# A change to a kernel

A Trainium2 kernel in raw Bass. Each change is traced through the code before it is run; then its result is given, and at the end why.

## The inputs

From the reference program:

~~~python
kernel_name = 'mk_xattn_ffn_d4_seqx_r8_e30cd0'
~~~

The reference program's inputs, by name, type and shape:

~~~text
x: float32 [4, 256, 128]
ctx_1024: float32 [4, 1601, 128]
mask_SxS2_fk1: float32 [256, 1601]
mask_1x1xSxS2_ik0: int32 [1, 1, 256, 1601]
L0_xattn_Wq: float32 [128, 128]
L0_xattn_bq: float32 [128]
L0_xattn_Wk: float32 [128, 128]
L0_xattn_bk: float32 [128]
L0_xattn_Wv: float32 [128, 128]
L0_xattn_bv: float32 [128]
L0_xattn_Wo: float32 [128, 128]
L0_xattn_bo: float32 [128]
L0_ffn_w_gate: float32 [512, 128]
L0_ffn_w_up: float32 [512, 128]
L0_ffn_w_down: float32 [128, 512]
L1_xattn_Wk: float32 [128, 128]
L1_xattn_Wv: float32 [128, 128]
L1_xattn_bv: float32 [128]
L1_xattn_Wq: float32 [128, 128]
L1_xattn_bq: float32 [128]
L1_xattn_Wo: float32 [128, 128]
L1_xattn_bo: float32 [128]
L1_ffn_ln1_w: float32 [128]
L1_ffn_ln1_b: float32 [128]
L1_ffn_w_qkv: float32 [128, 384]
L1_ffn_w_proj: float32 [128, 128]
L1_ffn_ln2_w: float32 [128]
L1_ffn_ln2_b: float32 [128]
L1_ffn_gate_w: float32 [128, 8]
L1_ffn_gate_b: float32 [8]
L1_ffn_w1: float32 [8, 128, 512]
L1_ffn_w2: float32 [8, 512, 128]
L2_xattn_w_q: float32 [128, 1024]
L2_xattn_w_k: float32 [128, 1024]
L2_xattn_w_v: float32 [128, 1024]
L2_xattn_w_o: float32 [1024, 128]
L2_ffn_clip_x: float32 [1]
L2_ffn_clip_down: float32 [1]
L2_ffn_w_gate: float32 [352, 128]
L2_ffn_w_up: float32 [352, 128]
L2_ffn_w_down: float32 [128, 352]
L3_xattn_Wq: float32 [128, 128]
L3_xattn_bq: float32 [128]
L3_xattn_Wk: float32 [128, 128]
L3_xattn_bk: float32 [128]
L3_xattn_Wv: float32 [128, 128]
L3_xattn_bv: float32 [128]
L3_xattn_Wo: float32 [128, 128]
L3_xattn_bo: float32 [128]
L3_ffn_U1: float32 [128, 32]
L3_ffn_V1: float32 [32, 512]
L3_ffn_b1: float32 [512]
L3_ffn_U2: float32 [512, 32]
L3_ffn_V2: float32 [32, 128]
L3_ffn_b2: float32 [128]
~~~

## The kernel

This version passes the check below. Parts that the changes do not touch are left out, as marked.

~~~python
from contextlib import ExitStack
import numpy as np
import concourse.bass as bass
from concourse import mybir
F32 = mybir.dt.float32
BF16 = mybir.dt.bfloat16
I32 = mybir.dt.int32
ALU = mybir.AluOpType
ACT = mybir.ActivationFunctionType
X = mybir.AxisListType.X
P = 128
D = 128
B, S, SC = 4, 256, 1601
TT = B * S // P
KT = (SC + P - 1) // P
SCP = KT * P
HEADS = 16
# ... lines 18 to 24 left out
EXPERTS, HID = 8, 512
VCOLS = 9
TWO_ONES = float(np.array([0x3F803F80], np.uint32).view(np.float32)[0])
MAX_ROW = 96
FF3, RANK = 512, 32
def pipelined(eng, total, unroll, lag, step, peel=1):
# ... lines 31 to 40 left out
    def __init__(self, eng, sem, per_step=0):
        self.eng, self.sem, self.per_step = eng, sem, per_step
# ... lines 43 to 51 left out
        self.nc, self.ctx, self.inp = nc, ctx, inp
# ... lines 53 to 57 left out
        self.ident = self.sb(ctx, "ident", [P, P], F32)
        self.identb = self.sb(ctx, "identb", [P, P], BF16)
        self.ones = self.sb(ctx, "ones", [P, P], F32)
        self.eps = self.sb(ctx, "eps", [P, 1], F32)
        self.bank = [ctx.enter_context(nc.psum_tensor(f"bank{i}", [P, 512], F32)) for i in range(4)]
        self.wide = [ctx.enter_context(nc.psum_tensor(f"wide{i}", [P, 1024], F32)) for i in range(2)]
        self.bank += [w[:, 512 * i:512 * (i + 1)] for w in self.wide for i in range(2)]
    def sb(self, ctx, name, shape, dt):
        return ctx.enter_context(self.nc.sbuf_tensor(name, shape, dt))
    def sem(self, name):
        self.sems.append(self.nc.alloc_semaphore(name=name))
        return self.sems[-1]
# ... lines 70 to 75 left out
    loaded, made = core.sem("start_loaded"), core.sem("start_made")
    with nc.Block() as block:
        @block.sync
        def _(sp):
            sp.dma_start(core.x[:, :, :], core.inp["x"].rearrange("(t p) d -> p t d", p=P)).then_inc(loaded, 16)
            sp.dma_start(core.ident[:, :], core.inp["ident"]).then_inc(loaded, 16)
            sp.wait_ge(loaded, 16 * 2)
        @block.vector
        def _(dve):
            dve.memset(core.ones[:, :], 1.0)
            dve.memset(core.eps[:, :], LN_EPS)
            dve.wait_ge(loaded, 16 * 2)
            dve.tensor_copy(core.identb[:, :], core.ident[:, :]).then_inc(made, 1)
            dve.wait_ge(made, 1)
def layernorm_stage(core, name, src, dst, dstT=None, affine=None, loads=()):
    nc = core.nc
    loaded, affine_in = core.sem(name + "_loaded"), core.sem(name + "_affine_in")
    chain, dev_ready, dev_done = core.sem(name + "_chain"), core.sem(name + "_var"), core.sem(name + "_std")
    normed, turned, copied = core.sem(name + "_normed"), core.sem(name + "_turned"), core.sem(name + "_copied")
# ... lines 95 to 101 left out
        block = ctx.enter_context(nc.Block())
        @block.sync
        def _(sp):
            n = 0
            if affine:
                for i in range(2):
                    sp.dma_start(wb[:, i, :], affine[i].partition_broadcast(P)).then_inc(affine_in, 16)
            for tile, dram in loads:
                sp.dma_start(tile, dram).then_inc(loaded, 16)
                n += 1
            if n:
                sp.wait_ge(loaded, 16 * n)
        @block.scalar
        def _(act):
            act.wait_ge(dev_ready, 1)
            act.activation(std[:, :], var[:, :], ACT.Sqrt).then_inc(dev_done, 1)
            if dstT is not None:
                act.wait_ge(turned, 1)
                act.activation(dstT[:, 0:512], core.bank[0][:, :], ACT.Copy).then_inc(copied, 1)
        @block.tensor
        def _(pe):
            if dstT is not None:
                for t in range(TT):
                    pe.wait_ge(normed, t + 1)
                    ins = pe.transpose(core.bank[t // 4][:, (t % 4) * P:(t % 4 + 1) * P], dst[:, t, :], core.ident[:, :])
                    if t % 4 == 3:
                        ins.then_inc(turned, 1)
# ... lines 129 to 172 left out
    part1, rest, part2, part3 = (core.sem(name + s) for s in ("_part1", "_rest", "_part2", "_part3"))
# ... lines 174 to 185 left out
        block = ctx.enter_context(nc.Block())
# ... lines 187 to 310 left out
def attention_stage(core, name, acc, wo, heads, dh, nk, load_operands, dmas, load_values, scores_rhs, lhs, vtile, mask):
    nc = core.nc
    units, kts = B * heads, (nk + P - 1) // P
    tiles = 2 * units
    UN = 8
    RING = UN // 2
    EXP, TURN, RECIP, PV, OUT, ACC = 1, 3, 3, 4, 5, 6
# ... lines 318 to 322 left out
    lanes = min(P // col_tile, kts)
    loaded = [core.sem(f"{name}_loaded{i}") for i in range(RING)]
    v_loaded = [core.sem(f"{name}_v_loaded{i}") for i in range(RING)]
# ... lines 326 to 328 left out
     acc_done, setup, passed) = (core.sem(f"{name}_{s}") for s in names)
# ... lines 330 to 334 left out
        prT = core.sb(ctx, name + "_prT", [P, 2, kts, P], F32)
        mx = core.sb(ctx, name + "_mx", [P, 2, nch], F32)
        nmx = core.sb(ctx, name + "_nmx", [P, 4], F32)
        tot = core.sb(ctx, name + "_tot", [P, 4], F32)
        rtot = core.sb(ctx, name + "_rtot", [P, 4], F32)
        u_sb = core.sb(ctx, name + "_u", [P, 2, P], F32)
        block = ctx.enter_context(nc.Block())
# ... lines 342 to 345 left out
        def place(u):
            return (u // heads, u % heads) if heads > 1 else (u, 0)
# ... lines 348 to 351 left out
        def _(sp):
            def step(v, k):
                u = RING * v + k
                if not isinstance(v, int) or v > 0:
                    sp.wait_ge(scores_ready, nch * (2 * u - 6))
                load_operands(sp, *place(u), k, loaded[k])
                if not isinstance(v, int) or v > 0:
                    sp.wait_ge(pv_done, 2 * u - 6)
                load_values(sp, *place(u), k, v_loaded[k])
            pipelined(sp, units, RING, 0, step)
# ... lines 362 to 491 left out
def turned_attention_stage(core, name, acc, wo, nk, ring, share, lags, load_operands, dmas, load_values, ks, qs, qx, vs, mask,
                           maskT):
    nc = core.nc
    ROWS, EXP, PV, OUT, ACC = lags
# ... lines 496 to 505 left out
    lanes = min(4, kts)
    per = npc // ng
    o_at, r_at = min(1, ng - 1), min(2, ng - 1)
    loaded = [core.sem(f"{name}_loaded{i}") for i in range(ring // share)]
    v_loaded = [core.sem(f"{name}_v_loaded{i}") for i in range(ring // share)]
# ... lines 511 to 513 left out
     u_out, wo_done, recip_done, acc_done, setup, passed) = (core.sem(f"{name}_{s}") for s in names)
# ... lines 515 to 521 left out
        prT = core.sb(ctx, name + "_prT", [P, 2, kts, S], F32)
        mx = core.sb(ctx, name + "_mx", [P, 2, 2, npc // 2], F32) if mask else None
        nmx = core.sb(ctx, name + "_nmx", [P, 2, 2], F32)
        rest = core.sb(ctx, name + "_rest", [P, 2], F32)
        zero = core.sb(ctx, name + "_zero", [P, 2], F32)
        parts = core.sb(ctx, name + "_parts", [P, 2, 2, 3], BF16)
        rtot = core.sb(ctx, name + "_rtot", [P, 2, 2], F32)
        u_sb = core.sb(ctx, name + "_u", [P, 2, S], F32)
        block = ctx.enter_context(nc.Block())
# ... lines 531 to 534 left out
        def place(v, k, lag):
            u = ring * v + k - lag
            if share == 1:
                return u // HEADS, u % HEADS
            return (k - lag) % B, ring // B * v + (k - lag) // B
        @block.sync
        def _(sp):
            def step(v, k):
                u = ring * v + share * k
                if not isinstance(v, int) or v > 0:
                    sp.wait_ge(turned_ready, ng * (u - ring + share))
                load_operands(sp, *place(v, share * k, 0), k, loaded[k])
                if not isinstance(v, int) or v > 0:
                    sp.wait_ge(pv_done, u - ring + share)
                load_values(sp, *place(v, share * k, 0), k, v_loaded[k])
            pipelined(sp, units // share, ring // share, 0, step)
# ... lines 551 to 721 left out
    spread, mixed, added = core.sem(name + "_spread"), core.sem(name + "_mixed"), core.sem(name + "_added")
# ... lines 723 to 725 left out
        block = ctx.enter_context(nc.Block())
        @block.tensor
        def _(pe):
            pe.wait_ge(spread, 1)
            pe.matmul(core.bank[0][:, 0:D], bvb[:, :], wo_t, start=True, stop=True).then_inc(mixed, 1)
        @block.vector
        def _(dve):
            dve.tensor_scalar(bvb[:, :], core.ones[:, :], bv, None, ALU.mult).then_inc(spread, 1)
            dve.wait_ge(mixed, 1)
            dve.tensor_tensor(row[:, :], core.bank[0][:, 0:D], bo, ALU.add).then_inc(added, 1)
            dve.wait_ge(added, 1)
            dve.tensor_tensor(acc[:, :, :], acc[:, :, :], row[:, :].unsqueeze(1).broadcast_to([P, TT, D]),
                              ALU.add).then_inc(added, 1)
            dve.wait_ge(added, 2)
# ... lines 740 to 759 left out
        block = ctx.enter_context(nc.Block())
# ... lines 761 to 818 left out
            def values(v, k):
                b = 2 * v + k
                first = isinstance(v, int) and b == 0
                pe.wait_ge(ctx_in[k], 16 * (v + 1))
                for kt in range(KT):
                    for c, (at, w) in enumerate(halves):
                        n = kt * nh + c
                        if not (first and n < 2):
                            pe.wait_ge(v_evac, KT * nh * b + n - 1)
                        pe.matmul(vbank[(KT * nh * k + n) % 2][:, 0:w], ctxb[:, k, kt * P:(kt + 1) * P],
                                  wv[:, at:at + w], start=True, stop=True).then_inc(v_ready, 1)
            pipelined(pe, B, 2, 0, values)
        @block.scalar
        def _(act):
            def queries(v, k):
                m = 2 * v + k
                if not isinstance(v, int) or v > 0:
                    act.wait_ge(qk_stored[k], 16 * v)
                for j in range(per):
                    for c in range(2):
                        act.wait_ge(qk_ready, 2 * per * m + 2 * j + c + 1)
                        act.activation(qk[:, k, j, c * 512:(c + 1) * 512], qkbank[c][:, :], ACT.Copy).then_inc(qk_evac, 1)
            over_blocks(act, queries)
        @block.vector
        def _(dve):
            def queries(v, k):
                m = 2 * v + k
                if not isinstance(v, int) or v > 0:
                    dve.wait_ge(qk_ready, 2 * per * (m - 1))
                for c in range(2):
                    dve.wait_ge(q_ready, 2 * m + c + 1)
                    dve.tensor_scalar(qb[:, k, c * 512:(c + 1) * 512], qbank[c][:, :], bq, scale,
                                      ALU.add, ALU.mult).then_inc(q_evac, 1)
            over_blocks(dve, queries)
            def values(v, k):
                b = 2 * v + k
                if not isinstance(v, int) or v > 0:
                    dve.wait_ge(v_stored[k], 16 * v)
                for kt in range(KT):
                    for c, (at, w) in enumerate(halves):
                        n = kt * nh + c
                        dve.wait_ge(v_ready, KT * nh * b + n + 1)
                        dve.tensor_copy(vb[:, k, at // dh:(at + w) // dh, kt * dh:(kt + 1) * dh],
                                        vbank[(KT * nh * k + n) % 2][:, 0:w].rearrange("p (h d) -> p h d", d=dh)
                                        ).then_inc(v_evac, 1)
            pipelined(dve, B, 2, 0, values)
# ... lines 865 to 870 left out
     added) = (core.sem("ffn0_" + s) for s in names)
# ... lines 872 to 890 left out
        block = ctx.enter_context(nc.Block())
# ... lines 892 to 1004 left out
    logits_ready, up_ready, gelu_done, down_ready, added = (core.sem("moe_" + s) for s in names)
# ... lines 1006 to 1014 left out
        block = ctx.enter_context(nc.Block())
# ... lines 1016 to 1021 left out
        def _(sp):
            def step(v, k):
                e = 2 * v + k
                if not isinstance(v, int) or v > 0:
                    sp.wait_ge(down_ready, 2 * (e - 1))
                sp.dma_start(w1b[:, k, :], w1[e]).then_inc(w_in[k], 16)
                sp.dma_start(w2b[:, k, :, :], w2[e]).then_inc(w_in[k], 16)
            pipelined(sp, EXPERTS, 2, 0, step)
# ... lines 1030 to 1057 left out
        def _(act):
            def step(v, k):
                i = 4 * v + k
                for c in range(4):
                    act.wait_ge(up_ready, 4 * i + c + 1)
                    if c == 0 and not early(v, k, 0, 2):
                        act.wait_ge(down_ready, i - 1)
                    act.activation(hid[:, k % 2, c, :], up_bank[c][:, :], ACT.Gelu_apprx_tanh).then_inc(gelu_done, 1)
            pipelined(act, steps, 4, 0, step)
# ... lines 1067 to 1105 left out
        sb = lambda n, shape, dt: core.sb(ctx, "ffn2_" + n, shape, dt)
# ... lines 1107 to 1126 left out
        block = ctx.enter_context(nc.Block())
        bank = core.bank
# ... lines 1129 to 1239 left out
    p_ready, p_out, h_ready, gelu_done, q_ready, q_out, o_ready, biased, added, stored = (core.sem("ffn3_" + s) for s in names)
# ... lines 1241 to 1245 left out
        block = ctx.enter_context(nc.Block())
        bank = core.bank
        half = lambda c: slice(c * 512, (c + 1) * 512)
# ... lines 1249 to 1271 left out
        def _(act):
            for c in range(2):
                for i in range(NC):
                    act.wait_ge(h_ready, NC * c + i + 1)
                    act.activation(hT[:, c, i, :], bank[2 + i][:, :], ACT.Gelu_apprx_tanh, bias=b1[:, i:i + 1]).then_inc(gelu_done, 1)
# ... lines 1277 to 1291 left out
        def _(sp):
            out = core.inp["out"].rearrange("(t p) d -> p t d", p=P)
            for c in range(2):
                sp.wait_ge(added, c + 1)
                sp.dma_start(out[:, 4 * c:4 * c + 4, :], core.x[:, 4 * c:4 * c + 4, :]).then_inc(stored, 16)
            sp.wait_ge(stored, 32)
def small_head_layer(core, name, acc, mask_tile, turned, from_ctx, qkv_w, worep, qk_bias, v_bias, wo_t, bo, late_loads=()):
# ... lines 1299 to 1302 left out
    k_parts = nc.dram_tensor(name + "_k_parts", (nb, HEADS, 3, 8, cols), BF16, kind="Internal").ap()
    q_stack = nc.dram_tensor(name + "_q_stack", (HEADS, 3, 3, 8, B * S), BF16, kind="Internal").ap()
    v_rows = nc.dram_tensor(name + "_v_rows", (nb, P, HEADS, cols // P * VCOLS), F32, kind="Internal").ap()
    STACK = 72
# ... lines 1307 to 1309 left out
    with ExitStack() as ctx:
        half = (share * nk + 1) // 2
        words = [core.sb(ctx, name + n, [P, slots * w], F32) for n, w in (("_ks", half), ("_qs", share * S // 2),
                                                                          ("_qx", share * S // 2))]
        ks, qs, qx = (w[:, :].bitcast(BF16).rearrange("p (s c) -> p s c", s=slots) for w in words)
        vs = core.sb(ctx, name + "_vs", [P, slots, share * kts, VCOLS], F32)
# ... lines 1316 to 1339 left out
        else:
            def cut(tile, k, n, start, size):
# ... lines 1342 to 1347 left out
def quad_attention_stage(core, name, acc, wot, load_operands, load_values, ks, qx, vs, mask, maskT):
    nc = core.nc
    UNITS, QUADS = B * HEADS, B * HEADS // 4
    RING, PRT, V_RING = 6, 6, 3
    TURN = 3
    half = (SC + 1) // 2
    PIECES = [(qt, at, min(half, SC - at)) for qt in range(2) for at in (0, half)]
# ... lines 1355 to 1360 left out
     recip_done, normed, mixed, mixed_out, out_ready, added, setup) = (core.sem(f"{name}_{s}") for s in names)
    loaded = [core.sem(f"{name}_loaded{i}") for i in range(RING)]
    v_loaded = [core.sem(f"{name}_v_loaded{i}") for i in range(V_RING)]
    S_WIDE, W_BANK, U_BANK, R_BANK = core.wide, core.bank[0:2], core.bank[2], core.bank[3]
    LAST = UNITS + TURN + 4
    with ExitStack() as ctx:
        junk = core.sb(ctx, name + "_junk", [P, 2, half], F32)
        prT = core.sb(ctx, name + "_prT", [P, PRT, KT, S], F32)
        mx = core.sb(ctx, name + "_mx", [P, 2, 2, 2, 2], F32)
        nmx = core.sb(ctx, name + "_nmx", [P, 2, 2, 2], F32)
        rest = core.sb(ctx, name + "_rest", [P, 2, 2], F32)
        zero = core.sb(ctx, name + "_zero", [P, 2, 2], F32)
        parts = core.sb(ctx, name + "_parts", [P, 2, 2, 2, 3], BF16)
        u_sb = core.sb(ctx, name + "_u", [P, S], F32)
        rtot = core.sb(ctx, name + "_rtot", [P, 2, 4], F32)
        heads_out = core.sb(ctx, name + "_heads", [P, 2, D], F32)
        outT = core.sb(ctx, name + "_outT", [P, S], F32)
        block = ctx.enter_context(nc.Block())
# ... lines 1379 to 1387 left out
        def _(sp):
            for u in range(UNITS):
                b, h = u // HEADS, u % HEADS
                if u >= RING:
                    sp.wait_ge(turned, NG * (u - RING + 1))
                load_operands(sp, b, h, u % RING, loaded[u % RING])
                if u % 4 == 0:
                    q = u // 4
                    if q >= V_RING:
                        sp.wait_ge(pv_done, q - V_RING + 1)
                    load_values(sp, b, h, q % V_RING, v_loaded[q % V_RING])
        @block.tensor
        def _(pe):
            def score_piece(s, n):
# ... lines 1402 to 1407 left out
                qt, at, w = PIECES[n]
# ... lines 1409 to 1413 left out
            def turned_group(s, g):
# ... lines 1415 to 1423 left out
                for j in range(m):
                    at, keys = (kt + j) * P, min(P, SC - (kt + j) * P)
# ... lines 1426 to 1429 left out
            def rows(s):
# ... lines 1431 to 1443 left out
            def values(s):
# ... lines 1445 to 1460 left out
            def turn_u(s):
                if quad_chunk(s) is None or quad_chunk(s)[1] != len(CHUNKS) - 1:
                    return
                q = quad_chunk(s)[0]
                pe.wait_ge(u_out, q + 1)
                for qt in range(2):
                    ins = pe.transpose(U_BANK[:, S + qt * P:S + (qt + 1) * P], u_sb[:, qt * P:(qt + 1) * P], core.ident[:, :])
                ins.then_inc(u_turned, 1)
            def mix(s):
                b = batch_end(s)
                if b is None:
                    return
                pe.wait_ge(normed, 4 * b + 4)
                p = min((s - 1) // 2, UNITS // 2)
                pe.wait_ge(rows_in, p)
                for qt in range(2):
                    ins = pe.transpose(R_BANK[:, qt * P:(qt + 1) * P], heads_out[:, qt, :], core.ident[:, :])
                ins.then_inc(mixed, 1)
            def output(s):
                b = batch_end(s)
                if b is None:
                    return
                pe.wait_ge(mixed_out, b + 1)
                for qt in range(2):
                    ins = pe.matmul(R_BANK[:, S + qt * P:S + (qt + 1) * P], outT[:, qt * P:(qt + 1) * P], wot,
                                    start=True, stop=True)
                ins.then_inc(out_ready, 1)
# ... lines 1488 to 1505 left out
        def _(act):
            def exponent(s, g):
# ... lines 1508 to 1512 left out
                keys = min(P, SC - kt * P)
# ... lines 1514 to 1520 left out
            for s in range(LAST):
                for g in range(NG):
# ... lines 1523 to 1529 left out
                    if g == 3 and pair_rows(s) is not None:
                        p = pair_rows(s)
                        at = 2 * p % RING
# ... lines 1533 to 1536 left out
                    if g == 3 and batch_end(s) is not None:
                        b = batch_end(s)
                        act.wait_ge(mixed, b + 1)
                        if b > 0:
                            act.wait_ge(out_ready, b)
                        act.activation(outT[:, :], R_BANK[:, 0:S], ACT.Copy).then_inc(mixed_out, 1)
        @block.gpsimd
        def _(pool):
            pool.memset(zero[:, :, :], 0.0).then_inc(cut, 1)
            pool.wait_ge(cut, 1)
            for p in range(UNITS // 2):
                c = p % 2
                high, mid, low = (parts[:, c, :, :, i] for i in range(3))
                pool.wait_ge(max_ready, p + 1)
                if p >= 2:
                    pool.wait_ge(rows_ready, p - 1)
                pool.tensor_tensor(high, nmx[:, c, :, :], zero[:, :, :], ALU.add).then_inc(cut, 1)
                pool.wait_ge(cut, 3 * p + 2)
                pool.tensor_tensor(rest[:, :, :], nmx[:, c, :, :], high, ALU.subtract).then_inc(cut, 1)
                pool.wait_ge(cut, 3 * p + 3)
                pool.tensor_tensor(mid, rest[:, :, :], zero[:, :, :], ALU.add).then_inc(cut, 1)
                pool.wait_ge(cut, 3 * p + 4)
                pool.tensor_tensor(low, rest[:, :, :], mid, ALU.subtract).then_inc(cut_done, 1)
        @block.vector
        def _(dve):
            dve.memset(prT[:, :, KT - 1, :], 0.0).then_inc(setup, 1)
            dve.memset(U_BANK[:, 0:S], 0.0).then_inc(setup, 1)
            def maximum(s, n):
# ... lines 1565 to 1567 left out
                qt, at, w = PIECES[n]
                dve.wait_ge(scored, 4 * s + n + 1)
                if e == 0 and n == 0 and p >= 2:
                    dve.wait_ge(max_ready, p - 1)
                dve.tensor_tensor_reduce(junk[:, n % 2, 0:w], S_WIDE[n % 2][:, 0:w], mask(qt, at, w), 1.0, LOWEST, ALU.add, ALU.max,
                                         mx[:, p % 2, qt, e, n % 2:n % 2 + 1]).then_inc(drained, 1)
                if e == 1 and n == 3:
                    dve.wait_ge(drained, 4 * s + 4)
                    if p >= 2:
                        dve.wait_ge(cut_done, p - 1)
                    dve.tensor_reduce(nmx[:, p % 2, :, :], mx[:, p % 2, :, :, :], X, ALU.max, negate=True).then_inc(max_ready, 1)
            def normalise(s):
# ... lines 1580 to 1582 left out
                lanes = U_BANK[:, S:2 * S].rearrange("p (t j c) -> p t j c", t=2, j=4)
                dve.wait_ge(u_turned, q + 1)
                if q % 4 == 0 and q > 0:
                    dve.wait_ge(mixed, q // 4)
                dve.reciprocal(rtot[:, :, :], lanes[:, :, :, 8]).then_inc(recip_done, 1)
                dve.wait_ge(recip_done, q + 1)
                out = heads_out[:, :, q % 4 * 32:(q % 4 + 1) * 32].rearrange("p t (j d) -> p t j d", j=4)
                dve.tensor_tensor(out, lanes[:, :, :, 0:8], rtot[:, :, :].unsqueeze(3).broadcast_to([P, 2, 4, 8]),
                                  ALU.mult).then_inc(normed, 1)
            for s in range(LAST):
# ... lines 1593 to 1597 left out
                if batch_end(s) is not None:
                    b = batch_end(s)
                    tiles = acc[:, 2 * b:2 * b + 2, :]
                    dve.wait_ge(out_ready, b + 1)
                    dve.tensor_tensor(tiles, tiles, R_BANK[:, S:2 * S].rearrange("p (t d) -> p t d", t=2),
                                      ALU.add).then_inc(added, 1)
            dve.wait_ge(added, B)
def masked_head_layer(core, name, acc, mask, maskT, qkv_w, qk_bias, v_bias, wot, bo):
    nc = core.nc
    k_parts = nc.dram_tensor(name + "_k_parts", (B, HEADS, 3, 8, SCP), BF16, kind="Internal").ap()
    q_stack = nc.dram_tensor(name + "_q_stack", (HEADS, 3, 3, 8, B * S), BF16, kind="Internal").ap()
    v_rows = nc.dram_tensor(name + "_v_rows", (B, P, HEADS, KT * VCOLS), F32, kind="Internal").ap()
    STACK, RING, V_RING = 72, 6, 3
    half = (SC + 1) // 2
    with ExitStack() as ctx:
        k_words = core.sb(ctx, name + "_ks", [P, RING * half], F32)
        q_words = core.sb(ctx, name + "_qx", [P, RING * S // 2], F32)
        ks = k_words[:, :].bitcast(BF16).rearrange("p (s c) -> p s c", s=RING)
        qx = q_words[:, :].bitcast(BF16).rearrange("p (s c) -> p s c", s=RING)
        vs = core.sb(ctx, name + "_vs", [P, V_RING, 4, KT * VCOLS], F32)
        def clear(pool, sem):
            spans = k_words[:, :].rearrange("p (r e c) -> p r e c", e=2, c=half)
            fills = [(k_words[64:P, :], 0.0), (spans[MAX_ROW:MAX_ROW + 6, :, 1, :], TWO_ONES),
                     (spans[MAX_ROW:MAX_ROW + 3, :, 1, :], 0.0), (spans[MAX_ROW:MAX_ROW + 3, :, 0, :], TWO_ONES),
                     (q_words[64:P, :], 0.0)]
            for n, (block, value) in enumerate(fills):
                pool.memset(block, value).then_inc(sem, 1)
                pool.wait_ge(sem, n + 1)
        split_project_stage(core, name + "_proj", qkv_w, qk_bias, 8.0 ** -0.5, True, k_parts, q_stack, v_rows, clear, [])
        bias_stage(core, name + "_bias", acc, v_bias, wot, bo)
        def load(sp, b, h, k, sem):
            keys = k_parts[b, h, :, :, 0:SC].rearrange("i d c -> (i d) c").unsqueeze(0).broadcast_to([3, 24, SC])
            sp.dma_start(ks[0:STACK, k, 0:SC], keys).then_inc(sem, 16)
            sp.dma_start(qx[0:STACK, k, :], q_stack[h, :, :, :, b * S:(b + 1) * S].rearrange("j i d c -> (j i d) c")).then_inc(sem, 16)
# ... lines 1632 to 1637 stand in the diff
    per = heads // blocks
    qk = nc.dram_tensor(name + "_qk", (blocks, P, per, B * S), F32, kind="Internal").ap()
    v_rows = nc.dram_tensor(name + "_v_rows", (B, P, heads, KT * dh), F32, kind="Internal").ap()
    wide_project_stage(core, name + "_proj", heads, dh, wq_blocks, wk_blocks, bq, float(dh) ** -0.5, wv, qk, v_rows)
    with ExitStack() as ctx:
        qs = core.sb(ctx, name + "_qs", [P, 4, S], F32)
        vs = core.sb(ctx, name + "_vs", [P, 4, KT, dh], F32)
        def load(sp, b, h, k, sem):
            m, j = (h // per, h % per) if per > 1 else (h, 0)
            sp.dma_start(qs[:, k, :], qk[m, :, j, bass.ds(b * S, S)]).then_inc(sem, 16)
        def load_values(sp, b, h, k, sem):
            sp.dma_start(vs[:, k, :, :], v_rows[b, :, h, :].rearrange("p (t d) -> p t d", d=dh)).then_inc(sem, 16)
        attention_stage(core, name + "_attn", acc, worep, heads, dh, SC, load, 1, load_values,
                        lambda k, b, at, w: core.ctxT[:, b, at:at + w],
                        lambda k, qt: qs[:, k, qt * P:(qt + 1) * P],
                        lambda k, kt: vs[:, k, kt, :], zeros)
def pair_layer(core, name, acc, wq, wk, wv, wo):
    nc = core.nc
    DH, GROUPS = 64, B * HEADS // 2
    STEPS, SPARE = 2 * GROUPS, KT * P - SC
    RING = core.bank[0:3]
    U_BANK, S_WIDE = core.bank[3], core.wide
    SLOTS = ("T0", "T1", "X0", "T2", "T3", "X1", "O", "T4", "T5", "X2", "T6", "X3")
    BY_ACT = {0, 1, 2, 3, 4, 7, 8, 10}
    names = ("scored", "drained", "max_ready", "exp_done", "item_ready", "freed_by_act", "freed_by_dve", "pv_done",
             "u_out", "recip_done", "added", "cleared")
    (scored, drained, max_ready, exp_done, item_ready, freed_by_act, freed_by_dve, pv_done, u_out, recip_done, added,
     cleared) = (core.sem(f"{name}_{s}") for s in names)
    def has(s, k):
        kind = SLOTS[k][0]
# ... lines 1668 to 1679 left out
    PIECES = [(0, 1024), (1024, SC - 1024)]
    def score_count(s, p, h):
        return 4 * s + 2 * p + h + 1
    with ExitStack() as ctx:
# ... lines 1684 to 1687 left out
        prT = core.sb(ctx, name + "_prT", [P, 2 * KT, P], F32)
        u_sb = core.sb(ctx, name + "_u", [P, 2, P], F32)
        zeros = core.sb(ctx, name + "_zeros", [P, 1024], F32)
        mx = core.sb(ctx, name + "_mx", [P, 2, 2, 2], F32)
        nmx = core.sb(ctx, name + "_nmx", [P, 2, 2], F32)
        tot = core.sb(ctx, name + "_tot", [P, 4, 2], F32)
        rtot = core.sb(ctx, name + "_rtot", [P, 2, 2], F32)
        block = ctx.enter_context(nc.Block())
        def place(s):
            g = s // 2
            return g // 8, g % 8, g % 2, s % 2
# ... lines 1699 to 1701 left out
        def _(pe):
            def bank_free(s, k):
# ... lines 1704 to 1710 left out
                if SLOTS[j] == "O":
                    pe.wait_ge(added, 2 * (before - 2) + 2)
# ... lines 1713 to 1716 left out
            def scores(s, p):
                _, _, slot, qt = place(s)
# ... lines 1719 to 1721 left out
                at, width = PIECES[p]
                for c in range(0, width, 512):
                    w = min(512, width - c)
                    for h in range(2):
                        if c == 0 and score_count(s, p, h) > 2:
                            pe.wait_ge(drained, score_count(s, p, h) - 2)
                        rows = slice(DH * h, DH * (h + 1))
# ... lines 1729 to 1760 left out
            def emit(s, k):
                if not has(s, k):
                    return
                kind, i = SLOTS[k][0], int(SLOTS[k][1:] or 0)
# ... lines 1765 to 1776 left out
            def values(s):
# ... lines 1778 to 1804 left out
        def take(eng, copy, scaled, s, k, freed):
            if not has(s, k):
                return
            kind, i = SLOTS[k][0], int(SLOTS[k][1:] or 0)
# ... lines 1809 to 1824 left out
        def _(act):
            copy = lambda out, src: act.activation(out, src, ACT.Copy)
            for s in range(-2, STEPS + 2):
                for k in (0, 1, 2, 3, 4, 7, 8, 10):
                    take(act, copy, None, s, k, freed_by_act)
                if 0 <= s < STEPS:
                    act.wait_ge(max_ready, s + 1)
                    for h in range(2):
                        if h == 0 and s >= 4:
                            act.wait_ge(recip_done, s - 3)
                        act.activation(sc[:, s % 2, h, 0:SC], sc[:, s % 2, h, 0:SC], ACT.Exp, bias=nmx[:, s % 2, h:h + 1],
                                       scale=1.0, accum_out=tot[:, s % 4, h:h + 1]).then_inc(exp_done, 1)
        @block.vector
        def _(dve):
# ... lines 1839 to 1842 left out
            def drain(s, p):
                at, w = PIECES[p]
                for h in range(2):
                    if p == 0 and h == 0 and s >= 2:
                        dve.wait_ge(item_ready, made[s - 1, 10])
                    dve.wait_ge(scored, score_count(s, p, h))
                    dve.tensor_tensor_reduce(sc[:, s % 2, h, at:at + w], S_WIDE[h][:, 0:w], zeros[:, 0:w], 1.0, LOWEST,
                                             ALU.add, ALU.max, mx[:, s % 2, h, p:p + 1]).then_inc(drained, 1)
            for s in range(-2, STEPS + 2):
                if 0 <= s < STEPS:
                    drain(s, 0)
                if 2 <= s <= STEPS + 1:
                    t = s - 2
                    dve.wait_ge(pv_done, t + 1)
                    dve.tensor_copy(u_sb[:, t % 2, :], U_BANK[:, 0:P]).then_inc(u_out, 1)
                take(dve, dve.tensor_copy, scaled, s, 5, freed_by_dve)
                if 2 <= s <= STEPS + 1:
                    t = s - 2
                    b, _, _, qt = place(t)
                    tile = acc[:, 2 * b + qt, :]
                    dve.wait_ge(exp_done, 2 * t + 2)
                    dve.reciprocal(rtot[:, t % 2, :], tot[:, t % 4, :]).then_inc(recip_done, 1)
                    dve.wait_ge(recip_done, t + 1)
                    dve.wait_ge(item_ready, made[s, 6])
                    dve.scalar_tensor_tensor(tile, U_BANK[:, P:2 * P], rtot[:, t % 2, 0:1], tile, ALU.mult,
                                             ALU.add).then_inc(added, 1)
                    dve.wait_ge(added, 2 * t + 1)
                    dve.scalar_tensor_tensor(tile, RING[6 % 3][:, 0:P], rtot[:, t % 2, 1:2], tile, ALU.mult,
                                             ALU.add).then_inc(added, 1)
                if 0 <= s < STEPS:
                    drain(s, 1)
                    dve.wait_ge(drained, score_count(s, 1, 1))
                    dve.tensor_reduce(nmx[:, s % 2, :], mx[:, s % 2, :, :], X, ALU.max, negate=True).then_inc(max_ready, 1)
                take(dve, dve.tensor_copy, scaled, s, 9, freed_by_dve)
                take(dve, dve.tensor_copy, scaled, s, 11, freed_by_dve)
            dve.wait_ge(added, 2 * STEPS)
# ... lines 1879 to 1882 left out
        def _(dve):
            dve.memset(tile, 0.0).then_inc(done, 1)
            dve.wait_ge(done, 1)
def build(nc, inp):
    with ExitStack() as top:
        core = Core(nc, top, inp)
        start_stage(core)
        with ExitStack() as ctx:
            sb = lambda n, shape, dt=F32: core.sb(ctx, n, shape, dt)
            w, worep, wot = sb("a0_w", [P, 3, D]), sb("a0_worep", [P, HEADS, D + 1]), sb("a0_wot", [P, D])
# ... lines 1893 to 1901 left out
                def _(dve):
                    dve.tensor_scalar(mask[:, :, :], mask[:, :, :], -1e9, None, ALU.mult).then_inc(scaled, 1)
                    dve.wait_ge(scaled, 1)
# ... lines 1905 to 1913 left out
        with ExitStack() as ctx:
            sb = lambda n, shape, dt=F32: core.sb(ctx, n, shape, dt)
            wv, wot, cols, bo = sb("a1_wv", [P, D]), sb("a1_wot", [P, 1, D]), sb("a1_cols", [P, 2]), sb("a1_bo", [P, D])
            zeros = sb("a1_zeros", [P, 512])
            layernorm_stage(core, "ln1a", core.x, core.xn, core.xnT, loads=[
                (wv[:, :], inp["a1_wv"]), (wot[:, 0, :], inp["a1_wot"]), (cols[:, :], inp["a1_cols"]),
                (bo[:, :], inp["a1_bo"].partition_broadcast(P))])
            zero_mask_stage(core, "a1_zeroed", zeros[:, :])
            bias_stage(core, "a1_bias", core.x, cols[:, 1:2], wot[:, 0, :], bo[:, :])
            wide_head_layer(core, "a1", core.x, 1, D, [inp["a1_wq"]], [inp["a1_wk"].unsqueeze(1)],
                            cols[:, 0:1], wv, wot, lambda qt, at, n: zeros[:, 0:n])
        core.end_layer()
        with ExitStack() as ctx:
            sb = lambda n, shape, dt=F32: core.sb(ctx, n, shape, dt)
            y = sb("f1_y", [P, TT, D])
# ... lines 1929 to 1940 stand in the diff
                (rank[:, :], inp["rank"].partition_broadcast(P))])
            moe_stage(core, y, core.xnT, inp["e1_w1"], inp["e1_w2"], gw[:, :], gb[:, :], rank[:, :])
        core.end_layer()
        with ExitStack() as ctx:
            sb = lambda n, shape, dt=F32: core.sb(ctx, n, shape, dt)
            wq, wk, wv = (sb("a2_" + n, [P, HEADS * 64]) for n in ("wq", "wk", "wv"))
            wo = sb("a2_wo", [P, HEADS // 2, D])
            layernorm_stage(core, "ln2a", core.x, core.xn, core.xnT, loads=[
                (wq[:, :], inp["a2_wq"]), (wk[:, :], inp["a2_wk"]), (wv[:, :], inp["a2_wv"]), (wo[:, :, :], inp["a2_wo"])])
            pair_layer(core, "a2", core.x, wq, wk, wv, wo)
        core.end_layer()
        with ExitStack() as ctx:
            sb = lambda n, shape, dt=F32: core.sb(ctx, n, shape, dt)
# ... lines 1954 to 1960 left out
        with ExitStack() as ctx:
            sb = lambda n, shape, dt=F32: core.sb(ctx, n, shape, dt)
            w, wot = sb("a3_w", [P, 3, D]), sb("a3_wot", [P, D])
# ... lines 1964 to 1976 left out
                    def _(dve):
                        dve.tensor_scalar(mask[:, :, :], seen[:, :, :], 0.0, MASKED, ALU.is_equal,
                                          ALU.mult).then_inc(scaled3, 1)
                        dve.tensor_scalar(maskT[:, :, :], seenT[:, :, :], 0.0, MASKED, ALU.is_equal,
                                          ALU.mult).then_inc(scaled3, 1)
                        dve.wait_ge(scaled3, 2)
# ... lines 1983 to 1993 left out
def lay_out(inputs):
# ... lines 1995 to 2004 left out
    def replicate(wo_rows, dh, sums=0):
        H = wo_rows.shape[0] // dh
        tile = max(dh, 32)
        out = np.zeros((P, H, D + sums), np.float32)
        for j in range(P // tile):
            if sums:
                out[j * tile + dh, :, D] = 1.0
            out[j * tile:j * tile + dh, :, :D] = wo_rows.reshape(H, dh, D).transpose(1, 0, 2)
        return out
    for n, pre in (("a0", "L0_xattn_"), ("a3", "L3_xattn_")):
        a[n + "_w"] = np.stack([g[pre + k].T for k in ("Wq", "Wk", "Wv")], 1)
        if n == "a0":
            a[n + "_worep"] = replicate(g[pre + "Wo"].T, 8, 1)
        a[n + "_wot"] = g[pre + "Wo"].T
        a[n + "_cols"] = np.stack([g[pre + k] for k in ("bq", "bk", "bv")], 1)
        a[n + "_bo"] = g[pre + "bo"]
    a["f0_w"] = np.stack([g["L0_ffn_w_gate"].T, g["L0_ffn_w_up"].T,
                          g["L0_ffn_w_down"].T.reshape(4, P, D).transpose(1, 0, 2).reshape(P, FF0)], 1)
    a["a1_wq"], a["a1_wk"], a["a1_wv"] = g["L1_xattn_Wq"].T, g["L1_xattn_Wk"], g["L1_xattn_Wv"].T
# ... lines 2024 to 2030 stand in the diff
    a["e1_w1"] = g["L1_ffn_w1"]
    a["e1_w2"] = g["L1_ffn_w2"].reshape(EXPERTS, 4, P, D).transpose(0, 2, 1, 3)
    a["a2_wq"], a["a2_wk"], a["a2_wv"] = g["L2_xattn_w_q"], g["L2_xattn_w_k"], g["L2_xattn_w_v"]
    a["a2_wo"] = g["L2_xattn_w_o"].reshape(HEADS // 2, P, D).transpose(1, 0, 2)
    gu = np.ones((2, 3 * P, D), np.float32)
    gu[0, :FF2], gu[1, :FF2] = g["L2_ffn_w_gate"], g["L2_ffn_w_up"]
    a["f2_wgu"] = gu.reshape(6, P, D).transpose(1, 0, 2)
    a["f2_wdn"] = g["L2_ffn_w_down"]
    a["f2_clip_x"], a["f2_clip_down"] = g["L2_ffn_clip_x"], g["L2_ffn_clip_down"]
    a["f3_u1"], a["f3_v1"] = g["L3_ffn_U1"], g["L3_ffn_V1"]
    a["f3_b1"] = g["L3_ffn_b1"].reshape(4, P).T
    a["f3_u2"] = g["L3_ffn_U2"].reshape(4, P, RANK).transpose(1, 0, 2)
    a["f3_v2"], a["f3_b2"] = g["L3_ffn_V2"], g["L3_ffn_b2"]
    return {k: np.ascontiguousarray(v) for k, v in a.items()}
def kernel(**inputs):
# ... lines 2046 to 2049 left out
    inp = {n: nc.dram_tensor("in_" + n, a.shape, mybir.dt.from_np(a.dtype), kind="ExternalInput").ap()
           for n, a in arrays.items()}
    inp["out"] = nc.dram_tensor("out_x", (B * S, D), F32, kind="ExternalOutput").ap()
# ... lines 2053 to 2055 left out
~~~

## The check

Each version is built for the chip and then run in the instruction-level simulator with its race detector on. The run must end, and the outputs must be finite and agree with the reference within bounds. A version can fail by a data race, a semaphore race, a deadlock, NaN or inf, wrong values, a read of memory that it has not written, or a refusal by the build. The simulator fills memory that was never written with NaN and refuses most reads of bytes that still belong to an earlier tile. The race detector takes semaphore waits and drains, with what follows from them, as order. Queue order serves between TensorE's matmuls and transposes, except in the row-tile case below; on another engine it does not order a compute instruction's write after an earlier compute instruction's read, whatever the distance. It also counts as data races, when nothing orders them, two engines on one PSUM bank and 32-partition quadrant, reads included; two matmuls from different row tiles of one tiling mode into one bank and quadrant; and two Pool instructions in which different Q7 cores both read or both write the same 16 partitions, the cores being counted from each operand's start partition. A wait on an engine's compute instruction covers its earlier compute instructions. Most reads of SBUF or PSUM bytes last written under another tensor's name are refused, padding included.

## Change 1, to the kernel above

~~~diff
--- before.py
+++ after.py
@@ -1632,6 +1632,220 @@
         def load_values(sp, b, h, k, sem):
             sp.dma_start(vs[:, k, :, :], v_rows[b, :, h:h + 4, :]).then_inc(sem, 16)
         quad_attention_stage(core, name + "_attn", acc, wot, load, load_values, ks, qx, vs, mask, maskT)
+def self_attention_layer(core, name, acc, qkv_w, zeros, wot):
+    nc = core.nc
+    UNITS, PAIRS, QUADS = B * HEADS, B * HEADS // 2, B * HEADS // 4
+    PER_BATCH, KTS = HEADS // 2, S // P
+    STACK, ROWS_AT, TURN, PV, OUT = 72, 2, 3, 6, 7
+    LAST = PER_BATCH * (B - 1) + 16
+    k_parts = nc.dram_tensor(name + "_k_parts", (1, HEADS, 3, 8, B * S), BF16, kind="Internal").ap()
+    q_stack = nc.dram_tensor(name + "_q_stack", (HEADS, 3, 3, 8, B * S), BF16, kind="Internal").ap()
+    v_rows = nc.dram_tensor(name + "_v_rows", (1, P, HEADS, B * KTS * VCOLS), F32, kind="Internal").ap()
+    names = ("scored", "max_ready", "cut", "cut_done", "rows_ready", "rows_in", "turned", "exp_done", "pv_done",
+             "u_out", "u_turned", "recip_done", "normed", "mixed", "mixed_out", "out_ready", "added", "setup")
+    with ExitStack() as ctx:
+        k_words = core.sb(ctx, name + "_ks", [P, HEADS * B * S // 2], F32)
+        q_words = core.sb(ctx, name + "_qx", [P, HEADS * B * S // 2], F32)
+        ks = k_words[:, :].bitcast(BF16).rearrange("p (h c) -> p h c", h=HEADS)
+        qx = q_words[:, :].bitcast(BF16).rearrange("p (h c) -> p h c", h=HEADS)
+        vs = core.sb(ctx, name + "_vs", [P, HEADS, B * KTS * VCOLS], F32)
+        half = B * S // 2
+        pads = [(words[STACK:MAX_ROW + 6, :].rearrange("p (h e c) -> p h e c", e=2, c=half)[:, :, e, :],
+                 core.inp["m1_pad"][i, :, e, :].unsqueeze(1).broadcast_to([MAX_ROW + 6 - STACK, HEADS // 2, half]))
+                for i, words in enumerate((k_words, q_words)) for e in range(2)]
+        split_project_stage(core, name + "_proj", qkv_w, zeros, 8.0 ** -0.5, False, k_parts, q_stack, v_rows,
+                            lambda pool, sem: None, pads)
+        (scored, max_ready, cut, cut_done, rows_ready, rows_in, turned, exp_done, pv_done, u_out, u_turned,
+         recip_done, normed, mixed, mixed_out, out_ready, added, setup) = (core.sem(f"{name}_{s}") for s in names)
+        loaded = [core.sem(f"{name}_loaded{i}") for i in range(PER_BATCH)]
+        v_loaded = core.sem(name + "_v_loaded")
+        S_WIDE, W_BANK, U_BANK, R_BANK = core.wide, core.bank[0:2], core.bank[2], core.bank[3]
+        prT = core.sb(ctx, name + "_prT", [P, 8, KTS, S], F32)
+        nmx = core.sb(ctx, name + "_nmx", [P, 2, 2, 2], F32)
+        rest = core.sb(ctx, name + "_rest", [P, 2, 2], F32)
+        zero = core.sb(ctx, name + "_zero", [P, 2, 2], F32)
+        parts = core.sb(ctx, name + "_parts", [P, 2, 2, 2, 3], BF16)
+        u_sb = core.sb(ctx, name + "_u", [P, S], F32)
+        rtot = core.sb(ctx, name + "_rtot", [P, 2, 4], F32)
+        heads_out = core.sb(ctx, name + "_heads", [P, 2, D], F32)
+        outT = core.sb(ctx, name + "_outT", [P, S], F32)
+        block = ctx.enter_context(nc.Block())
+        def place(p):
+            return p // PER_BATCH, 2 * (p % PER_BATCH)
+        def quad_at(t, lag):
+            q = (t - lag) // 2
+            return q if t >= lag and (t - lag) % 2 == 0 and q < QUADS else None
+        def batch_at(t, lag):
+            b = (t - lag) // PER_BATCH
+            return b if t >= lag and (t - lag) % PER_BATCH == 0 and b < B else None
+        @block.sync
+        def _(sp):
+            for i in range(PER_BATCH):
+                for h in (2 * i, 2 * i + 1):
+                    keys = k_parts[0, h, :, :, :].rearrange("i d c -> (i d) c").unsqueeze(0).broadcast_to([3, 24, B * S])
+                    sp.dma_start(ks[0:STACK, h, :], keys).then_inc(loaded[i], 16)
+                    sp.dma_start(qx[0:STACK, h, :], q_stack[h, :, :, :, :].rearrange("j i d c -> (j i d) c")).then_inc(loaded[i], 16)
+                if i == 0:
+                    sp.dma_start(vs[:, :, :], v_rows[0, :, :, :]).then_inc(v_loaded, 16)
+            sp.wait_ge(v_loaded, 16)
+        @block.tensor
+        def _(pe):
+            def scores(p):
+                b, h = place(p)
+                if p < PER_BATCH:
+                    pe.wait_ge(loaded[p], 64)
+                if p >= 2:
+                    pe.wait_ge(max_ready, p - 1)
+                for e in range(2):
+                    for qt in range(2):
+                        at = (2 * e + qt) * S
+                        ins = pe.matmul(S_WIDE[p % 2][:, at:at + S], qx[0:STACK, h + e, b * S + qt * P:b * S + (qt + 1) * P],
+                                        ks[0:STACK, h + e, b * S:(b + 1) * S], start=True, stop=True)
+                ins.then_inc(scored, 1)
+            def rows(t, p):
+                pe.wait_ge(cut_done, p + 1)
+                if p > 0:
+                    pe.wait_ge(rows_in, p)
+                if t >= 15:
+                    pe.wait_ge(added, min((t - 15) // PER_BATCH + 1, B))
+                for qt in range(2):
+                    ins = pe.matmul(R_BANK[MAX_ROW:MAX_ROW + 6, qt * P:(qt + 1) * P],
+                                    parts[:, p % 2, qt, :, :].rearrange("p e i -> p (e i)"), core.identb[:, :],
+                                    start=True, stop=True)
+                ins.then_inc(rows_ready, 1)
+            def turned_scores(p):
+                b, h = place(p)
+                pe.wait_ge(rows_in, p + 1)
+                for e in range(2):
+                    if p > 0:
+                        pe.wait_ge(exp_done, 2 * (p - 1) + e + 1)
+                    for kt in range(KTS):
+                        at = b * S + kt * P
+                        ins = pe.matmul(W_BANK[e][:, kt * S:(kt + 1) * S], ks[0:MAX_ROW + 6, h + e, at:at + P],
+                                        qx[0:MAX_ROW + 6, h + e, b * S:(b + 1) * S], start=True, stop=True)
+                    ins.then_inc(turned, 1)
+            def values(q):
+                b, h = place(2 * q)
+                if q == 0:
+                    pe.wait_ge(setup, 1)
+                    pe.wait_ge(v_loaded, 16)
+                else:
+                    pe.wait_ge(normed, q)
+                pe.wait_ge(exp_done, 4 * q + 4)
+                for kt in range(KTS):
+                    for j in range(4):
+                        ins = pe.matmul(U_BANK[32 * j:32 * j + VCOLS, 0:S],
+                                        vs[:, h + j, (KTS * b + kt) * VCOLS:(KTS * b + kt + 1) * VCOLS],
+                                        prT[:, (4 * q + j) % 8, kt, :], start=(kt == 0), stop=(kt == KTS - 1))
+                ins.then_inc(pv_done, 1)
+            def turn_u(q):
+                pe.wait_ge(u_out, q + 1)
+                for qt in range(2):
+                    ins = pe.transpose(U_BANK[:, S + qt * P:S + (qt + 1) * P], u_sb[:, qt * P:(qt + 1) * P], core.ident[:, :])
+                ins.then_inc(u_turned, 1)
+            def mix(t, b):
+                pe.wait_ge(normed, 4 * b + 4)
+                pe.wait_ge(rows_in, min(t - ROWS_AT, PAIRS - 1) + 1)
+                for qt in range(2):
+                    ins = pe.transpose(R_BANK[:, qt * P:(qt + 1) * P], heads_out[:, qt, :], core.ident[:, :])
+                ins.then_inc(mixed, 1)
+            def output(b):
+                pe.wait_ge(mixed_out, b + 1)
+                for qt in range(2):
+                    ins = pe.matmul(R_BANK[:, S + qt * P:S + (qt + 1) * P], outT[:, qt * P:(qt + 1) * P], wot,
+                                    start=True, stop=True)
+                ins.then_inc(out_ready, 1)
+            for t in range(LAST):
+                if t < PAIRS:
+                    scores(t)
+                if batch_at(t, 15) is not None:
+                    output(batch_at(t, 15))
+                if 0 <= t - ROWS_AT < PAIRS:
+                    rows(t, t - ROWS_AT)
+                if quad_at(t, PV) is not None:
+                    values(quad_at(t, PV))
+                if 0 <= t - TURN < PAIRS:
+                    turned_scores(t - TURN)
+                if quad_at(t, OUT) is not None:
+                    turn_u(quad_at(t, OUT))
+                if batch_at(t, 14) is not None:
+                    mix(t, batch_at(t, 14))
+        @block.scalar
+        def _(act):
+            for t in range(LAST):
+                if 0 <= t - ROWS_AT < PAIRS:
+                    p = t - ROWS_AT
+                    b, h = place(p)
+                    act.wait_ge(rows_ready, p + 1)
+                    act.activation(qx[MAX_ROW:MAX_ROW + 6, h:h + 2, b * S:(b + 1) * S],
+                                   R_BANK[MAX_ROW:MAX_ROW + 6, 0:S].unsqueeze(1).broadcast_to([6, 2, S]),
+                                   ACT.Copy).then_inc(rows_in, 1)
+                if quad_at(t, PV) is not None:
+                    q = quad_at(t, PV)
+                    act.wait_ge(pv_done, q + 1)
+                    if q > 0:
+                        act.wait_ge(u_turned, q)
+                    act.activation(u_sb[:, :], U_BANK[:, 0:S], ACT.Copy).then_inc(u_out, 1)
+                if 0 <= t - TURN < PAIRS:
+                    p = t - TURN
+                    for e in range(2):
+                        if e == 0 and p >= 4:
+                            act.wait_ge(pv_done, p // 2 - 1)
+                        act.wait_ge(turned, 2 * p + e + 1)
+                        act.activation(prT[:, (2 * p + e) % 8, :, :], W_BANK[e][:, :].rearrange("p (t q) -> p t q", q=S),
+                                       ACT.Exp).then_inc(exp_done, 1)
+                if batch_at(t, 14) is not None:
+                    b = batch_at(t, 14)
+                    act.wait_ge(mixed, b + 1)
+                    if b > 0:
+                        act.wait_ge(out_ready, b)
+                    act.activation(outT[:, :], R_BANK[:, 0:S], ACT.Copy).then_inc(mixed_out, 1)
+        @block.gpsimd
+        def _(pool):
+            pool.memset(zero[:, :, :], 0.0).then_inc(cut, 1)
+            pool.wait_ge(cut, 1)
+            for p in range(PAIRS):
+                c = p % 2
+                high, mid, low = (parts[:, c, :, :, i] for i in range(3))
+                pool.wait_ge(max_ready, p + 1)
+                if p >= 2:
+                    pool.wait_ge(rows_ready, p - 1)
+                pool.tensor_tensor(high, nmx[:, c, :, :], zero[:, :, :], ALU.add).then_inc(cut, 1)
+                pool.wait_ge(cut, 3 * p + 2)
+                pool.tensor_tensor(rest[:, :, :], nmx[:, c, :, :], high, ALU.subtract).then_inc(cut, 1)
+                pool.wait_ge(cut, 3 * p + 3)
+                pool.tensor_tensor(mid, rest[:, :, :], zero[:, :, :], ALU.add).then_inc(cut, 1)
+                pool.wait_ge(cut, 3 * p + 4)
+                pool.tensor_tensor(low, rest[:, :, :], mid, ALU.subtract).then_inc(cut_done, 1)
+        @block.vector
+        def _(dve):
+            dve.memset(U_BANK[:, 0:S], 0.0).then_inc(setup, 1)
+            for t in range(LAST):
+                if t < PAIRS:
+                    dve.wait_ge(scored, t + 1)
+                    if t >= 2:
+                        dve.wait_ge(cut_done, t - 1)
+                    dve.tensor_reduce(nmx[:, t % 2, :, :].rearrange("p t e -> p e t"),
+                                      S_WIDE[t % 2][:, :].rearrange("p (e t c) -> p e t c", e=2, t=2), X, ALU.max,
+                                      negate=True).then_inc(max_ready, 1)
+                if quad_at(t, OUT) is not None:
+                    q = quad_at(t, OUT)
+                    lanes = U_BANK[:, S:2 * S].rearrange("p (t j c) -> p t j c", t=2, j=4)
+                    dve.wait_ge(u_turned, q + 1)
+                    if q % 4 == 0 and q > 0:
+                        dve.wait_ge(mixed, q // 4)
+                    dve.reciprocal(rtot[:, :, :], lanes[:, :, :, 8]).then_inc(recip_done, 1)
+                    dve.wait_ge(recip_done, q + 1)
+                    out = heads_out[:, :, q % 4 * 32:(q % 4 + 1) * 32].rearrange("p t (j d) -> p t j d", j=4)
+                    dve.tensor_tensor(out, lanes[:, :, :, 0:8], rtot[:, :, :].unsqueeze(3).broadcast_to([P, 2, 4, 8]),
+                                      ALU.mult).then_inc(normed, 1)
+                if batch_at(t, 15) is not None:
+                    b = batch_at(t, 15)
+                    tiles = acc[:, 2 * b:2 * b + 2, :]
+                    dve.wait_ge(out_ready, b + 1)
+                    dve.tensor_tensor(tiles, tiles, R_BANK[:, S:2 * S].rearrange("p (t d) -> p t d", t=2),
+                                      ALU.add).then_inc(added, 1)
+            dve.wait_ge(added, B)
 def wide_head_layer(core, name, acc, heads, dh, wq_blocks, wk_blocks, bq, wv, worep, zeros):
     nc = core.nc
     blocks = heads * dh // P
@@ -1929,12 +2143,11 @@
             layernorm_stage(core, "ln1f", core.x, y)
             with ExitStack() as inner:
                 sbi = lambda n, shape, dt=F32: core.sb(inner, n, shape, dt)
-                w, worep, zeros = sbi("m1_w", [P, 3, D]), sbi("m1_worep", [P, HEADS, D + 1]), sbi("m1_zeros", [P, 512])
+                w, wot, zeros = sbi("m1_w", [P, 3, D]), sbi("m1_wot", [P, D]), sbi("m1_zeros", [P, 512])
                 layernorm_stage(core, "ln1s", y, core.xn, core.xnT, affine=(inp["ln1_w"], inp["ln1_b"]), loads=[
-                    (w[:, :, :], inp["m1_w"]), (worep[:, :, :], inp["m1_worep"])])
+                    (w[:, :, :], inp["m1_w"]), (wot[:, :], inp["m1_wot"])])
                 zero_mask_stage(core, "m1_zeroed", zeros[:, :])
-                small_head_layer(core, "m1", y, None, (None,), False,
-                                 w, worep, zeros, None, None, None)
+                self_attention_layer(core, "m1", y, w, zeros, wot[:, :])
             gw, gb, rank = sb("e1_gw", [P, EXPERTS]), sb("e1_gb", [P, EXPERTS]), sb("e1_rank", [P, EXPERTS])
             layernorm_stage(core, "ln1e", y, core.xn, core.xnT, affine=(inp["ln2_w"], inp["ln2_b"]), loads=[
                 (gw[:, :], inp["e1_gw"]), (gb[:, :], inp["e1_gb"].partition_broadcast(P)),
@@ -2024,7 +2237,9 @@
     a["a1_wot"], a["a1_bo"] = g["L1_xattn_Wo"].T, g["L1_xattn_bo"]
     a["a1_cols"] = np.stack([g["L1_xattn_bq"], g["L1_xattn_bv"]], 1)
     a["m1_w"] = g["L1_ffn_w_qkv"].reshape(D, 3, D)
-    a["m1_worep"] = replicate(g["L1_ffn_w_proj"], 8, 1)
+    a["m1_wot"] = g["L1_ffn_w_proj"]
+    a["m1_pad"] = np.zeros((2, MAX_ROW + 6 - 72, 2, B * S // 2), np.float32)
+    a["m1_pad"][0, 24:27, 0], a["m1_pad"][0, 27:30, 1] = TWO_ONES, TWO_ONES
     for k in ("ln1_w", "ln1_b", "ln2_w", "ln2_b"):
         a[k] = g["L1_ffn_" + k]
     a["e1_gw"], a["e1_gb"] = g["L1_ffn_gate_w"], g["L1_ffn_gate_b"]
~~~

### Trace

1. Hunks in order.
 - Hunk 1 adds `self_attention_layer`: SBUF `k_words`, `q_words`, `vs`, `prT` (8 slots), `nmx`, `parts`, `u_sb`, `heads_out`, `outT`; PSUM S_WIDE (two wide pairs), W_BANK (banks 0, 1), U_BANK (2), R_BANK (3); 18 named semaphores plus `loaded[0..7]` and `v_loaded`; five engine programs over t = 0..39 (LAST = 8·3 + 16 = 40).
 - Hunk 2 replaces `worep` by `wot` and calls the new layer.
 - Hunk 3 replaces `m1_worep` by `m1_wot` and adds `m1_pad`, shape (2, 30, 2, 512).

2. Pads and operands. `k_words` has 16·1024/2 = 8192 words per partition, 512 per head. `words[72:102]` viewed `(h e c)` gives 8 pairs × 2 × 512, matching the pad broadcast [30, 8, 512]. Pad rows 24:27 are partitions 96..98 for even heads, and 27:30 are 99..101 for odd heads. `parts[:, c, qt, :, :]` flattened `(e i)` gives rows 0..2 for e = 0 and 3..5 for e = 1, so each head's ones select its own three maximum pieces. Who writes `ks[0:102]` before `turned_scores`? Partitions 0..71 come from the `loaded` DMAs and 72..101 from the pads passed to `split_project_stage`. That body is left out, so how it issues and waits for the pads is not judged.

3. Load counts. Per i there are two heads × two DMAs × 16 = 64, and `pe.wait_ge(loaded[p], 64)` asks for the full total for p < 8. Later batches reuse the same heads. `v_loaded` reaches 16. These agree.

4. Scores and maximum. `scores(p)` writes S_WIDE[p % 2] at (2e+qt)·256, one bank per e. The reduce views it `(e t c)` and writes `nmx` as `p e t`. Layouts agree. Rewriting pair p waits `max_ready >= p - 1`, which is the reduce of p − 2. `nmx` reuse waits `cut_done >= t - 1`. Closed.

5. Pool. `cut` starts at 1 and gains 3 per p, so `high` of p makes it 3p+2, `rest` 3p+3 and `mid` 3p+4, as waited. The next `rest` write is held by the wait for 3p+2 of its own p, which covers `low` of p − 1. `parts` reuse waits `rows_ready >= p - 1`. Closed.

6. W_BANK and prT. Bank e is rewritten after `exp_done >= 2(p-1)+e+1`. Slots for p = 4 are 0, 1, used by quad 0, and ScalarE waits `pv_done >= 1`; p = 6 waits 2. `values(0)` at t = 6 needs `exp_done >= 4`, and pairs 0 and 1 run on ScalarE at t = 3, 4. Closed.

7. U_BANK. `values(q)` makes four groups in four quadrants; by the Trainium skill's PSUM page, groups in different quadrants of one bank are independent, so the kt = 0 starts do not clear each other. Quad q > 0 waits `normed >= q`, and `turn_u(q-1)` waited `u_out >= q` before it. Is `rtot` overwritten while the earlier multiply reads it? `reciprocal` waits `u_turned >= q+1`, which follows `values(q)`, which waits `normed >= q`. Closed.

8. R_BANK, first batch. The last `rows` before `mix` at t = 14 is p = 12, and `mix` waits `rows_in >= 13`. `output(0)` at t = 15 waits `mixed_out >= 1`. VectorE then reads R_BANK[:, 256:512] and posts `added`. The next write to this bank is `rows(15, 13)`, guarded by:
 `if t >= 15: pe.wait_ge(added, min((t - 15) // PER_BATCH + 1, B))`.
 At t = 15 that asks `added >= 1`. The guard excludes a bank conflict with VectorE. The question becomes whether VectorE can reach the `added` instruction while TensorE stands there.

9. TensorE at t = 15, in issue order: `scores(15)`; `output(0)`; `rows(15, 13)`; `values` is skipped, since 15 − 6 = 9 is odd; `turned_scores(12)`; `turn_u(quad_at(15, 7))`. Here (15 − 7) = 8 is even, so q = 4 < 16 and `turn_u(4)` is due in this trip, after `rows`. It alone can carry `u_turned` from 4 to 5; `turn_u(3)` ran at t = 13.

10. VectorE at t = 15, in program order: the reduce for pair 15 (needs `scored >= 16`, issued at the top of TensorE's trip); then the `quad_at(t, OUT)` branch, also q = 4, with `dve.wait_ge(u_turned, q + 1)`, that is 5; only afterwards the `batch_at(t, 15)` branch with `.then_inc(added, 1)`. No other line increments this `added`, a semaphore freshly named for the layer.

11. So TensorE waits in `rows(15, 13)` for `added >= 1`; VectorE waits for `u_turned >= 5`; `u_turned` 5 comes from `turn_u(4)`, queued behind `rows(15, 13)`. Can TensorE pass the wait? The reordering that the Trainium skill's TensorE page describes only pulls weight loads ahead; matmuls start and complete in program order, and `turn_u(4)` is a transpose, which that page counts as a matmul. Even taken out of the bank question, the wait is on the instruction stream ahead of it. The cycle is closed.

12. Does another engine break it? ScalarE at t = 15 waits `rows_ready >= 14`, itself behind `rows(15, 13)`. At t = 14 it had copied `u_sb` for q = 4 and posted `u_out` 5, so `turn_u(4)` lacks only its turn. Pool stops after its maxima run out. None posts `added` or `u_turned`.

13. Is t = 15 reached at all? At t = 14 `values(4)` needs `normed >= 4`; quad 3 is normalised at t = 13 and its `u_turned` 4 was posted at TensorE's t = 13, where no `added` wait applies. `mix(0)` needs `normed >= 4` also. ScalarE finishes `turned` for p = 11 and posts `mixed_out`. VectorE's `mixed >= 1` wait for q = 4 would be met. Both engines arrive.

14. Remaining hunks. `m1_wot` holds the rows of `w_proj` with the orientation `replicate` used, and `outT` as stationary gives [query, D]. The VectorE products take one PSUM and one SBUF tensor. Tiles of the layer up to `outT` add about 90 KiB; the total cannot be formed, and no printed line points to an overflow.

15. Weighing: nothing printed fails before t = 15, and the three-way order at t = 15 (`rows` before `turn_u` on TensorE, normalise before the add on VectorE) stops on every schedule. The forecast is a deadlock at the end of the first batch, with `added` at 0 and `u_turned` at 4.

Verdict before the run: it deadlocks (chance of passing: 3 in 100).

### Result

The version deadlocked.

~~~text
DeadlockException: Deadlock detected!
simulate(): machine quiescent with 14 timeline(s) still parked — deadlock:
  Core 0: DVE waits for PE, PE waits for DVE.
  The program has branches, so an instruction said to be still to come may never run.
  Core 0: DVE is stuck at I-6096 (EventSemaphore, just before kernel.py:1837): m1_u_turned (Sem151) is 4 and must be >= 5. PE I-4992 (Matmult, kernel.py:1744) would add 1, but comes 8 instructions after I-4981, where PE is stuck; 11 more instructions would add to it.
  Core 0: PE is stuck at I-4981 (Matmult, kernel.py:1712): m1_added (Sem157) is 0 and must be >= 1. DVE I-6101 (TensorTensor, kernel.py:1846) would add 1, but comes 3 instru
~~~

## Trying a fix

Steps 8 to 12 found it: TensorE's `m1_added` wait of 1 precedes `turn_u(4)`, while VectorE's `m1_u_turned` wait of 5 precedes the add. One repair is to let the add follow `output(b)` without needing `turn_u`; moving it ahead of normalisation keeps the bank guard. The message is cut.

~~~diff
--- before.py
+++ after.py
@@ -1829,4 +1829,10 @@
                                       S_WIDE[t % 2][:, :].rearrange("p (e t c) -> p e t c", e=2, t=2), X, ALU.max,
                                       negate=True).then_inc(max_ready, 1)
+                if batch_at(t, 15) is not None:
+                    b = batch_at(t, 15)
+                    tiles = acc[:, 2 * b:2 * b + 2, :]
+                    dve.wait_ge(out_ready, b + 1)
+                    dve.tensor_tensor(tiles, tiles, R_BANK[:, S:2 * S].rearrange("p (t d) -> p t d", t=2),
+                                      ALU.add).then_inc(added, 1)
                 if quad_at(t, OUT) is not None:
                     q = quad_at(t, OUT)
@@ -1840,10 +1846,4 @@
                     dve.tensor_tensor(out, lanes[:, :, :, 0:8], rtot[:, :, :].unsqueeze(3).broadcast_to([P, 2, 4, 8]),
                                       ALU.mult).then_inc(normed, 1)
-                if batch_at(t, 15) is not None:
-                    b = batch_at(t, 15)
-                    tiles = acc[:, 2 * b:2 * b + 2, :]
-                    dve.wait_ge(out_ready, b + 1)
-                    dve.tensor_tensor(tiles, tiles, R_BANK[:, S:2 * S].rearrange("p (t d) -> p t d", t=2),
-                                      ALU.add).then_inc(added, 1)
             dve.wait_ge(added, B)
 def wide_head_layer(core, name, acc, heads, dh, wq_blocks, wk_blocks, bq, wv, worep, zeros):
~~~

At t = 15, 23, 31 and 39 the add needs only the reduces before it and `output(b)`, whose `mixed_out` comes from the previous trip. `added` then releases `rows`, and `turn_u` follows. The add and normalisation share no tile, and all semaphore totals and allocations stay the same. The remaining risk is a race or value error after the first batch that the deadlock hid; the later waits trace closed, so a pass is likely. Chance of passing: 88 in 100.

The patched version passed the check.

The run confirms that moving the add cures the deadlock and shows no hidden second fault in the simulator; the patched version was not run on a chip. Normalisation now queues behind `output(b)` in three trips, t = 15, 23 and 31, so there `reciprocal` can no longer run ahead of the `out_ready` wait; at t = 39 no quad is due. "The add needs only the reduces before it and `output(b)`" leaves out the normalisations of earlier trips, which also stand before the add; their `turn_u` calls stand before the guarded `rows`. "`added` then releases `rows`, and `turn_u` follows" is false at t = 39, where neither is due.

## Why change 1 failed

A set of waits is satisfiable only if each awaited increment can be reached in its own engine's program order. Before the change this call went to `small_head_layer`, so the new pair of queue orders did not exist.

A chip would likely hang too (not run). The Trainium skill's hang page lists an unsatisfiable set of semaphore waits as a cause, and its PSUM page calls the VectorE queue strict FIFO.

The trace in hindsight. The trace's forecast was right, and steps 9 to 11 decided it.

Step 1 is false in "five engine programs over t = 0..39": only the TensorE, ScalarE and VectorE programs loop over t; the sync program loops over `range(PER_BATCH)` and the Pool program over `range(PAIRS)`. The forecast does not rest on it.

Step 12 is false in "Pool stops after its maxima run out": pair 15's reduce lets `max_ready` reach 16, so Pool's p = 15 passes that wait and parks at `rows_ready >= 14`, which is 13 because `rows(15, 13)` has not run. The cycle is unaffected.

Step 15 is false in "the three-way order": two queue orders, on two engines, close it.

Step 2 left the pads to the unprinted `split_project_stage`. The patched version's pass settles that doubt for the simulator only; its build settles the space doubt of step 14.

To carry over. For each new wait, list the program of the engine that posts the awaited increment and of every engine that it in turn waits for. Check that the increment does not stand, directly or through other waits, behind a wait fed by an instruction queued after the new wait.
